# A change to a kernel

A Trainium2 kernel in raw Bass. Each change is traced through the code before it is run; then its result is given, and at the end why.

## The inputs

The reference program's inputs, by name, type and shape:

~~~text
L0_attn_x: float32 [2, 1024, 256]
L0_attn_wq: float32 [2048, 256]
L0_attn_wk: float32 [2048, 256]
L0_attn_wv: float32 [2048, 256]
L0_attn_wo: float32 [256, 2048]
L0_attn_q_norm_w: float32 [128]
L0_attn_k_norm_w: float32 [128]
L0_attn_rope_cos: float32 [256, 64]
L0_attn_rope_sin: float32 [256, 64]
L0_ffn_gate_w: float32 [32, 256]
L0_ffn_w_gate_up: float32 [32, 256, 352]
L0_ffn_w_down: float32 [32, 176, 256]
L0_ffn_ws_gate_up: float32 [256, 704]
L0_ffn_ws_down: float32 [352, 256]
~~~

## The kernel

This version passes the check below. Parts that the changes do not touch are left out, as marked.

~~~python
import numpy as np
import concourse.bass as bass
from concourse import mybir
from concourse.alu_op_type import AluOpType as ALU
from contextlib import ExitStack
F32 = mybir.dt.float32
F32R = mybir.dt.float32r
BF16 = mybir.dt.bfloat16
I32 = mybir.dt.int32
ACT = mybir.ActivationFunctionType
AX = mybir.AxisListType.X
P = 128
BLK = P // 32
B, T, D = 2, 1024, 256
H, DH = 16, 128
N = B * T
NT = N // P
TT = T // P
KC = D // P
CAP = 50.0
RMS_EPS, LN_EPS = 1e-6, 1e-5
E, G, TOPG, TOPK, C = 32, 8, 3, 6, 48
EG = E // G
FI = 176
FH = FI // 2
SI = 2 * FI
SFC = [(0, 128), (128, 128), (256, 96)]
ROUTE_SCALE = 16.0
LANE = 64
PAIRS = E // 2
WR = 8
XD = D + E
ACCR = N + P
ROUNDS = C // 8
NEG = -3.0e38
POS = 3.0e38
SR = 2
RING = TT
COLS = [T - P * j for j in range(TT)]
AT = [sum(COLS[:j]) for j in range(TT)]
PJ = 6
UNIT_ORDER = "q0 q1 k0 k1 ss sums op0 op1 v0 op2 op3 v1".split()
BEHIND = {"sums", "op0", "op1", "op2", "op3"}
PROLOGUE = "q0 q1 k0 k1 v0 v1 ss".split()
def units(b, old=True, new=True):
    return [(b, k) for k in UNIT_ORDER if (old if k in BEHIND else new)]
UNITS_FIRST = units(0, old=False) + units(1)
UNITS_HEAD = units(0) + units(1)
UNITS_LAST = units(0) + units(1, new=False)
UNITS_TAIL = units(0, new=False)
BASE1 = len(PROLOGUE) + len(UNITS_FIRST)
BASE_TAIL = BASE1 + (H - 2) * len(UNITS_HEAD) + len(UNITS_LAST)
UNITS_ALL = BASE_TAIL + len(UNITS_TAIL)
class Head:
    def __init__(self, h, kind):
        self.h = h
        self.first, self.last = kind == "first", kind == "last"
        self.units = {"first": UNITS_FIRST, "middle": UNITS_HEAD, "last": UNITS_LAST, "tail": UNITS_TAIL}[kind]
        self.base = {"first": len(PROLOGUE), "tail": BASE_TAIL}.get(kind, (h - 1) * len(UNITS_HEAD) + BASE1)
        self.parity = {"first": len(PROLOGUE), "tail": BASE_TAIL}.get(kind, BASE1) % 2
    def unit(self, b, k):
        n = self.units.index((b, k))
        return self.base + n + 1, PJ + (self.parity + n) % 2
CONSTS = 4
PADS = 12
SHARED_UNITS = N // 512 * len(SFC)
SHARED_FIRST = 5
SHARED_SECOND = 7
SHARED_THIRD = 8
def block_kernel(nc, x, xT_d, wqkv_d, wo_d, qn, kn, cos_d, sin_d, gw_d, wgu_d, wd_d, wsgu_d, wsd_d, out):
    rq_d = nc.dram_tensor("rq_rows", (B, T), F32, kind="Internal").ap()
    x1_d = nc.dram_tensor("x1_rows", (ACCR, XD), F32, kind="Internal").ap()
    acc_d = nc.dram_tensor("acc_rows", (2 * ACCR, D), F32, kind="Internal").ap()
    ctx = ExitStack()
    with ctx:
        def sb(name, shape, dt=F32):
            return ctx.enter_context(nc.sbuf_tensor(name, shape, dt))
        def sem(name):
            return ctx.enter_context(nc.semaphore(name))
# ... lines 80 to 88 left out
        def asb(name, shape, dt=F32):
            return att.enter_context(nc.sbuf_tensor(name, shape, dt))
        def pair(name, shape):
            return asb(name + "_hi", shape, F32R), asb(name + "_lo", shape, F32R)
        xT = pair("xT", [P, KC, N])
        xraw = asb("xraw", [P, KC, N])
        wraw = asb("wraw", [P, 2, KC, DH])
        wqk = pair("wqk", [P, 2, KC, DH])
        wv = asb("wv", [P, KC, DH])
        woraw = asb("woraw", [P, D])
        wo = pair("wo", [P, D])
        praw = asb("praw", [P, sum(COLS)])
        prob = pair("prob", [P, sum(COLS)])
        pacc = asb("pacc", [P, T])
        qraw = asb("qraw", [P, T])
        qhat = pair("qhat", [P, B, T])
        kT = pair("kT", [P, B, T])
        vS = pair("vS", [P, B, T])
        oT = pair("oT", [P, T])
        qsq = asb("qsq", [P, T])
        ksq = asb("ksq", [P, T])
        rqB = qsq
        sqT = asb("sqT", [P, 2 * 32 * TT])
        var = asb("var", [P, B, 2 * TT])
        rstd = asb("rstd", [P, B, 2 * TT])
        rsum = asb("rsum", [P, B, TT])
        sumT = asb("sumT", [P, 32 * TT])
        ghead = asb("ghead", [P, H])
        gcur = asb("gcur", [P, 1])
        gtmp = asb("gtmp", [P, 4, H])
        nrm = asb("nrm", [P, 3, 1])
        att.close()
        wgu = sb("wgu", [P, WR, 2, KC, 2 * FI])
        wd = sb("wd", [FH, WR, 2, 2, D])
        xg = sb("xg", [P, PAIRS, XD])
        gwT = sb("gwT", [P, KC, E])
        wsgu = sb("wsgu", [P, KC, 2 * SI])
        wsd = sb("wsd", [P, 3, D])
        silu_s = sb("silu_s", [P, SR, 512])
# ... lines 128 to 147 left out
        def rsb(name, shape, dt=F32):
            return route.enter_context(nc.sbuf_tensor(name, shape, dt))
# ... lines 150 to 164 left out
        x1T = shared.enter_context(nc.sbuf_tensor("x1T", [P, KC, N], F32))
        actS = shared.enter_context(nc.sbuf_tensor("actS", [P, 3, N], F32))
# ... lines 167 to 169 left out
        ps = ctx.enter_context(nc.psum_tensor("ps", [P, 8, 512], F32))
# ... lines 171 to 176 left out
        wohi_done, wolo_done = sem("wohi_done"), sem("wolo_done")
        pj_done, pj_free = sem("pj_done"), sem("pj_free")
        kvhi_done, qsq_done, ksq_done = sem("kvhi_done"), sem("qsq_done"), sem("ksq_done")
        folded, rsum_done = sem("folded"), sem("rsum_done")
        rq_done, rk_done, rq_out, rqB_in = sem("rq_done"), sem("rk_done"), sem("rq_out"), sem("rqB_in")
        qf_done, qhi_done, qlo_done = sem("qf_done"), sem("qhi_done"), sem("qlo_done")
        s_ready, tanh_done, exp_done = sem("s_ready"), sem("tanh_done"), sem("exp_done")
        mask_done, phi_done, plo_done = sem("mask_done"), sem("phi_done"), sem("plo_done")
        pacc_done, pv_done = sem("pacc_done"), sem("pv_done")
        ohi_done, o_evac = sem("ohi_done"), sem("o_evac")
        wv_free = sem("wv_free")
# ... lines 188 to 217 left out
        def _(sp):
# ... lines 219 to 225 left out
            def rq_broadcast(step, b):
                sp.wait_ge(rq_done, step + 1)
                sp.dma_start(rq_d[b].rearrange("(p j) -> p j", p=P), rstd[:, b, 0:TT]).then_inc(rq_out, 16)
                sp.wait_ge(rq_out, step * 16 + 16)
                sp.dma_start(rqB[:, :], rq_d[b:b + 1, :].to_broadcast([P, T])).then_inc(rqB_in, 16)
            sp.wait_ge(zeros_set, 1)
            zero = pacc[:, :]
            rows = acc_d.rearrange("(p r) d -> p (r d)", p=P)
            for c0 in range(0, 2 * ACCR // P * D, T):
# ... lines 235 to 247 left out
            rq_broadcast(H * B - 1, 1)
            sp.wait_ge(pj_free, UNITS_ALL)
            sp.dma_start(gwT[:, :, :], gw_d.rearrange("(c p) e -> p c e", p=P)).then_inc(moe_in, 16)
            sp.dma_start(wsgu[:, :, :], wsgu_d.rearrange("(c p) f -> p c f", p=P)).then_inc(moe_in, 16)
            for c, (f0, fn) in enumerate(SFC):
                sp.dma_start(wsd[0:fn, c, :], wsd_d[f0:f0 + fn, :]).then_inc(moe_in, 16)
            def expert_weights(p):
                sp.dma_start(wgu[:, p % WR], wgu_v[:, 2 * p:2 * p + 2]).then_inc(ew_in[p % WR], 16)
                sp.dma_start(wd[:, p % WR], wd_v[:, 2 * p:2 * p + 2]).then_inc(ew_in[p % WR], 16)
# ... lines 257 to 274 left out
        def _(pe):
            mm = nc.tensor.matmul
            pe.sem_inc(pv_done, RING)
            def mm3(out_, left, right, start, stop):
                mm(out_, left[0], right[0], start=start, stop=False)
                mm(out_, left[0], right[1], start=False, stop=False)
                return mm(out_, left[1], right[0], start=False, stop=stop)
            def of(pair_, *at_):
                return tuple(t[at_] for t in pair_)
            ALL = slice(None)
            def open_unit(count):
                if not isinstance(count, int) or count > 2:
                    pe.wait_ge(pj_free, count - 2)
            def project(what, b, count, bank_no):
                open_unit(count)
                bank = ps[:, bank_no, :]
                half = int(what[1])
                if what[0] in "qk":
                    m, t0 = "qk".index(what[0]), b * T + 512 * half
                    for c in range(KC):
                        last = mm3(bank, of(wqk, ALL, m, c, ALL), of(xT, ALL, c, slice(t0, t0 + 512)), c == 0, c == KC - 1)
                else:
                    for j in range(4):
# ... lines 298 to 301 left out
            def strip_sums(bank_no, c0, by_strip):
                for g in range(BLK):
                    last = mm(ps[32 * g:32 * g + 32, bank_no, c0:c0 + 32 * TT].rearrange("p (j r) -> p j r", r=32), ones[:, :],
                              by_strip[:, g], start=True, stop=True, tile_position=(0, 32 * g))
                return last
            def strips(row):
                return row.rearrange("p (j g r) -> p g j r", g=BLK, r=32)
            def sums_of_squares(step, count, bank_no):
                open_unit(count)
                pe.wait_ge(qsq_done, step + 1)
                strip_sums(bank_no, 0, qsq[:, :].rearrange("p (g j r) -> p g j r", g=BLK, r=32))
                pe.wait_ge(ksq_done, step * 2 + 2)
                strip_sums(bank_no, 32 * TT, strips(ksq[:, :])).then_inc(pj_done, 1)
            def scores(s, b, j):
                pe.wait_ge(tanh_done, s * TT + (1 if j == 0 else j))
                buf = ps[:, 2 * (j % 2):2 * (j % 2) + 2, :].rearrange("p k n -> p (k n)")
                for t0, t1 in ([(P * j, 512), (512, T)] if j < 4 else [(P * j, T)]):
                    last = mm3(buf[:, t0:t1], of(kT, ALL, b, slice(P * j, P * j + P)), of(qhat, ALL, b, slice(t0, t1)), True, True)
                last.then_inc(s_ready, 1)
            def values(s, b, j):
                if j == 0:
                    pe.wait_ge(o_evac, s + 1)
                pe.wait_ge(plo_done, s * TT + j + 1 + RING)
                o = ps[:, 4:6, :].rearrange("p k n -> p (k n)")
                for t0, t1 in ([(P * j, 512), (512, T)] if j < 4 else [(P * j, T)]):
                    last = mm3(o[:, t0:t1], of(vS, ALL, b, slice(P * j, P * j + P)), of(prob, ALL, slice(AT[j] + t0 - P * j, AT[j] + t1 - P * j)),
                               j == 0, (j == 3 and t1 == 512) or j == TT - 1)
                last.then_inc(pv_done, 1)
            def sums(s, b, count, bank_no):
                open_unit(count)
                pe.wait_ge(pacc_done, (s + 1) * TT + RING)
                strip_sums(bank_no, 0, strips(pacc[:, :])).then_inc(pj_done, 1)
            def out_proj(s, b, u, count, bank_no):
                open_unit(count)
                if u == 0:
                    pe.wait_ge(o_evac, s + 2)
                for i in range(2):
                    t0 = P * (2 * u + i)
                    last = mm3(ps[:, bank_no, D * i:D * i + D], of(oT, ALL, slice(t0, t0 + P)), of(wo, ALL, ALL), True, True)
                last.then_inc(pj_done, 1)
# ... lines 342 to 352 left out
            def step(hd, b, old=True, new=True):
                h, s = hd.h, hd.h * B + b
                if new:
                    if b == 1:
                        pe.wait_ge(wlo_done, h + 2)
                    project("q0", 1 - b, *hd.unit(b, "q0"))
                    project("q1", 1 - b, *hd.unit(b, "q1"))
                if old:
                    values(s - 1, 1 - b, 3)
                pe.wait_ge(qlo_done, s + 1)
                scores(s, b, 0)
                if new:
                    project("k0", 1 - b, *hd.unit(b, "k0"))
                if old:
                    values(s - 1, 1 - b, 4)
                if new:
                    project("k1", 1 - b, *hd.unit(b, "k1"))
                scores(s, b, 1)
                if old:
                    values(s - 1, 1 - b, 5)
                    values(s - 1, 1 - b, 6)
                    values(s - 1, 1 - b, 7)
                if new:
                    sums_of_squares(s + 1, *hd.unit(b, "ss"))
                scores(s, b, 2)
                scores(s, b, 3)
                if old:
                    sums(s - 1, 1 - b, *hd.unit(b, "sums"))
                    if b == 1:
                        pe.wait_ge(wolo_done, h + 1)
                    out_proj(s - 1, 1 - b, 0, *hd.unit(b, "op0"))
                scores(s, b, 4)
                if old:
                    out_proj(s - 1, 1 - b, 1, *hd.unit(b, "op1"))
                scores(s, b, 5)
                if new:
                    if b == 1:
                        pe.wait_ge(wv_in, (h + 2) * 16)
                    project("v0", 1 - b, *hd.unit(b, "v0"))
                if old:
                    out_proj(s - 1, 1 - b, 2, *hd.unit(b, "op2"))
                values(s, b, 0)
                if old:
                    out_proj(s - 1, 1 - b, 3, *hd.unit(b, "op3"))
                if new:
                    project("v1", 1 - b, *hd.unit(b, "v1"))
                values(s, b, 1)
                scores(s, b, 6)
                scores(s, b, 7)
                values(s, b, 2)
# ... lines 403 to 416 left out
            def shared_up(n):
                tc, (f0, fn) = n // 3, SFC[n % 3]
                if n >= 2:
                    pe.wait_ge(gu_read, n - 1)
                for u in range(2):
                    for k in range(KC):
                        last = mm(ps[0:fn, 4 + 2 * (n % 2) + u, :], wsgu[:, k, SI * u + f0:SI * u + f0 + fn],
                                  x1T[:, k, 512 * tc:512 * tc + 512], start=k == 0, stop=k == KC - 1)
                last.then_inc(gu_done, 1)
            def route_tokens(b):
                for i in range(TT * b, TT * b + TT):
                    if i % 4 == 0:
                        pe.wait_ge(x1t_read, 2 * (i // 4) + 2)
                    for c in range(KC):
                        last = mm(ps[:, 2, E * i:E * i + E], x1T[:, c, P * i:P * i + P], gwT[:, c, :], start=c == 0, stop=c == KC - 1)
                return last
            for n in range(2 * NT // 4):
                i0, c = 4 * (n // KC), n % KC
# ... lines 435 to 448 left out
            def shared_down(i):
                if i % 4 == 0:
                    pe.wait_ge(act_done, 3 * (i // 4) + 3)
                if i == 0:
                    pe.wait_ge(slot_done, 1)
                if i >= 2:
                    pe.wait_ge(sd_added, i - 1)
                for c, (f0, fn) in enumerate(SFC):
                    last = mm(ps[:, 2 + i % 2, 0:D], actS[0:fn, c, P * i:P * i + P], wsd[0:fn, c, :], start=c == 0, stop=c == 2)
                last.then_inc(sd_done, 1)
# ... lines 459 to 478 left out
            def slots_turned(n):
                q, c = n // KC, n % KC
                if c == 0:
                    pe.wait_ge(xg_in[q], 16 * 4)
                if n >= 2:
                    pe.wait_ge(xbt_read, n - 1 if n < 2 * KC else n)
                for r in range(4):
                    last = nc.tensor.transpose(ps[:, n % 2 if n < 2 * KC else 1, P * r:P * r + P], xg[:, 4 * q + r, P * c:P * c + P], ident[:, :])
                last.then_inc(xbt_done, 1)
            def gate_up(p):
                pe.wait_ge(ew_in[p % WR], 32 * (p // WR) + 32)
                pe.wait_ge(xbt_read, KC * (p // 4) + KC)
                if p == 0:
                    pe.wait_ge(gu_read, SHARED_UNITS)
                if p >= 2:
                    pe.wait_ge(eact_done, p - 1)
                for c in range(KC):
                    for u in range(2):
                        last = mm(ps[LANE * u:LANE * u + LANE, 4 + p % 2, 0:2 * FI], xbT[:, c, P * p + LANE * u:P * p + LANE * u + LANE],
                                  wgu[:, p % WR, u, c, :], start=c == 0, stop=c == KC - 1, tile_position=(0, LANE * u))
                last.then_inc(egu_done, 1)
            def turn_act(p):
                pe.wait_ge(eact_done, p + 1)
                if p == 0:
                    pe.wait_ge(xbt_read, 2 * KC)
                else:
                    pe.wait_ge(et_read, p)
                for f in range(2):
                    last = nc.tensor.transpose(ps[0:FH, 0, P * f:P * f + P],
                                               actE[:, p % 2, FH * f:FH * f + FH], ident[:, :])
                last.then_inc(et_done, 1)
            def expert_down(p):
                pe.wait_ge(et_read, p + 1)
                if p >= 2:
                    pe.wait_ge(ey_evac, p - 1)
                for f in range(2):
                    for u in range(2):
                        last = mm(ps[LANE * u:LANE * u + LANE, 6 + p % 2, 0:D], actT[:, p % 2, f, LANE * u:LANE * u + LANE],
                                  wd[:, p % WR, u, f, :], start=f == 0, stop=f == 1, tile_position=(0, LANE * u))
                last.then_inc(ey_done, 1)
# ... lines 519 to 532 left out
        def _(act):
            act.sem_inc(tanh_done, 1)
            act.dma_start(xraw[:, 1, 0:T], xT_d[P:D, 0:T]).then_inc(xT_in[0], 16)
            for dst_, src_ in ((gtmp[:, 0, :], cos_d), (gtmp[:, 1, :], sin_d), (nrm[:, 0, :], qn), (nrm[:, 1, :], kn)):
                act.dma_start(dst_, src_).then_inc(small_in, 16)
            def copy_hi(dst, src):
                return nc.scalar.activation(dst, src, ACT.Copy)
            for b in range(B):
                act.wait_ge(xT_in[b], 16 * KC)
                copy_hi(xT[0][:, :, b * T:b * T + T], xraw[:, :, b * T:b * T + T]).then_inc(xhi_done, 1)
            def squares_free(step):
                if not (isinstance(step, int) and step == 0):
                    act.wait_ge(folded, step)
            def projected(what, b, step, count, bank_no):
                act.wait_ge(pj_done, count)
                bank = ps[:, bank_no, :]
                cols = slice(512 * int(what[1]), 512 * int(what[1]) + 512)
                if what[0] == "k":
                    squares_free(step)
                    nc.scalar.activation(ksq[:, cols], bank, ACT.Square).then_inc(ksq_done, 1)
                copy_hi((kT if what[0] == "k" else vS)[0][:, b, cols], bank).then_inc(kvhi_done, 1)
            for n, what in enumerate(PROLOGUE):
                if what[0] in "kv":
                    projected(what, 0, 0, n + 1, PJ + n % 2)
            def tanh(s, b, j):
                t = s * TT + j
                act.wait_ge(s_ready, t + 1)
                if j == 0:
                    act.wait_ge(rk_done, s + 1)
                act.wait_ge(pacc_done, t + (2 if j == 0 else 1))
                act.wait_ge(plo_done, t + 1)
                buf = ps[:, 2 * (j % 2):2 * (j % 2) + 2, :].rearrange("p k n -> p (k n)")
                nc.scalar.activation(praw[:, AT[j]:AT[j] + COLS[j]], buf[:, P * j:T], ACT.Tanh,
                                     scale=rstd[:, b, TT + j:TT + j + 1]).then_inc(tanh_done, 1)
            def exp(s, j):
                act.wait_ge(tanh_done, s * TT + j + 2)
                tile = praw[:, AT[j]:AT[j] + COLS[j]]
                nc.scalar.activation(tile, tile, ACT.Exp, scale=CAP).then_inc(exp_done, 1)
            def hi(s, j):
                act.wait_ge(mask_done, s * TT + j + 1)
                act.wait_ge(pv_done, s * TT + j + 1)
                copy_hi(prob[0][:, AT[j]:AT[j] + COLS[j]], praw[:, AT[j]:AT[j] + COLS[j]]).then_inc(phi_done, 1)
            def output_hi(s):
                act.wait_ge(pv_done, s * TT + TT + RING)
                copy_hi(oT[0][:, :], ps[:, 4:6, :].rearrange("p k n -> p (k n)")).then_inc(ohi_done, 1)
            def step(hd, b, old=True, new=True):
                h, s = hd.h, hd.h * B + b
                if old:
                    hi(s - 1, 7)
                tanh(s, b, 0)
                if new:
                    projected("k0", 1 - b, s + 1, *hd.unit(b, "k0"))
                    projected("k1", 1 - b, s + 1, *hd.unit(b, "k1"))
                tanh(s, b, 1)
                if old:
                    output_hi(s - 1)
                exp(s, 0)
                exp(s, 1)
                tanh(s, b, 2)
                tanh(s, b, 3)
                hi(s, 0)
                hi(s, 1)
                exp(s, 2)
                exp(s, 3)
                if new:
                    projected("v0", 1 - b, s + 1, *hd.unit(b, "v0"))
                tanh(s, b, 4)
                hi(s, 2)
                exp(s, 4)
                tanh(s, b, 5)
                hi(s, 3)
                exp(s, 5)
                if new:
                    projected("v1", 1 - b, s + 1, *hd.unit(b, "v1"))
                tanh(s, b, 6)
                hi(s, 4)
                exp(s, 6)
                tanh(s, b, 7)
                hi(s, 5)
                exp(s, 7)
                hi(s, 6)
            first, last = Head(0, "first"), Head(H - 1, "last")
            step(first, 0, old=False)
            step(first, 1)
            with act.Fori(1, H - 1) as h:
                for b in range(B):
                    step(Head(h, "middle"), b)
            step(last, 0)
            step(last, 1, new=False)
            s = B * H
            hi(s - 1, 7)
            output_hi(s - 1)
            act.wait_ge(pj_free, UNITS_ALL)
            for n in range(2 * NT // 4):
                act.wait_ge(x1t_done, n + 1)
                nc.scalar.activation(x1T[:, n % KC, 512 * (n // KC):512 * (n // KC) + 512], ps[:, n % 2, :], ACT.Copy).then_inc(x1t_read, 1)
            def shared_halves(n):
                fn = SFC[n % 3][1]
                act.wait_ge(gu_done, n + 1)
                if n >= SR:
                    act.wait_ge(act_done, n - SR + 1)
                nc.scalar.activation(silu_s[0:fn, n % SR, :], ps[0:fn, 4 + 2 * (n % 2), :], ACT.Silu)
                nc.scalar.activation(up_s[0:fn, n % SR, :], ps[0:fn, 5 + 2 * (n % 2), :], ACT.Copy).then_inc(gu_read, 1)
            for n in range(2):
                shared_halves(n)
            act.wait_ge(diff_done, 1)
            nc.scalar.activation(wts[:, :, :], wts[:, :, :], ACT.Exp).then_inc(e_done, 1)
            for n in range(2, SHARED_UNITS):
                shared_halves(n)
            def expert_silu(p):
                act.wait_ge(egu_done, p + 1)
                if p >= 2:
                    act.wait_ge(eact_done, p - 1)
                nc.scalar.activation(silE[:, p % 2, :], ps[:, 4 + p % 2, 0:FI], ACT.Silu).then_inc(esil_done, 1)
            def expert_out(p):
                act.wait_ge(ey_done, p + 1)
                if p >= 4:
                    act.wait_ge(added, 16 * (p - 3))
                for u in range(2):
                    rows = slice(LANE * u, LANE * u + LANE)
                    ins = nc.scalar.activation(ye[rows, p % 4, :], ps[rows, 6 + p % 2, 0:D], ACT.Copy,
                                               scale=xg[rows, p, D + 2 * p + u:D + 2 * p + u + 1])
                ins.then_inc(ey_evac, 1)
# ... lines 656 to 660 left out
            for i in range(NT):
                act.wait_ge(nmr_done, i + 1)
                nc.scalar.activation(accA[:, i, :], yacc[:, i, :], ACT.Identity, bias=nmr[:, i:i + 1], scale=lnr[:, i:i + 1]).then_inc(norm_done, 1)
                act.wait_ge(norm_done, i + 1)
                act.dma_start(out_v[:, i, :], accA[:, i, :]).then_inc(out_done, 16)
        @block.gpsimd
        def _(pool):
            nc.gpsimd.memset(ones[:, :], 1.0).then_inc(consts, 1)
            nc.gpsimd.memset(mhalf[:, :], -0.5).then_inc(consts, 1)
            nc.gpsimd.memset(ident[:, :], 0.0).then_inc(consts, 1)
            nc.gpsimd.memset(pacc[:, :], 0.0).then_inc(zeros_set, 1)
            pool.wait_ge(consts, 3)
            nc.gpsimd.affine_select(out=ident[:, :], in_=ident[:, :], compare_op=ALU.not_equal, fill=1.0, base=0,
                                    pattern=[[1, P]], channel_multiplier=-1).then_inc(consts, 1)
            pool.wait_ge(consts, CONSTS)
            pool.wait_ge(g_done, 5)
            def square_queries(step, count):
                if not (isinstance(step, int) and step == 0):
                    pool.wait_ge(qf_done, step)
                pool.wait_ge(pj_free, count)
                q = qraw[:, :].rearrange("p (g r j) -> p g j r", g=BLK, r=32)
                nc.gpsimd.tensor_tensor(qsq[:, :].rearrange("p (g j r) -> p g j r", g=BLK, r=32), q, q, ALU.mult).then_inc(qsq_done, 1)
            def rms_queries(b, count):
                pool.wait_ge(pj_free, count)
                nc.gpsimd.tensor_tensor(rstd[:, b, 0:TT], var[:, b, 0:TT], mhalf[:, 0:TT], ALU.pow).then_inc(rq_done, 1)
            def rms_keys(b):
                nc.gpsimd.tensor_tensor(rstd[:, b, TT:2 * TT], var[:, b, TT:2 * TT], mhalf[:, TT:2 * TT], ALU.pow).then_inc(rk_done, 1)
            pool.sem_inc(pacc_done, RING)
            nc.gpsimd.tensor_copy(gcur[:, :], ghead[:, 0:1]).then_inc(gcur_done, 1)
            square_queries(0, PROLOGUE.index("q1") + 1)
            rms_queries(0, PROLOGUE.index("ss") + 1)
            rms_keys(0)
            def mask(s, j):
                t = s * TT + j
                pool.wait_ge(exp_done, t + 1)
                diag = praw[:, AT[j]:AT[j] + P]
                pool.sem_inc(waited, 1)
                nc.gpsimd.affine_select(out=diag, in_=diag, compare_op=ALU.is_ge, fill=0.0, base=0,
                                        pattern=[[1, P]], channel_multiplier=-1).then_inc(mask_done, 1)
            def accumulate(s, j):
                t = s * TT + j
                if j == 0 and not (isinstance(s, int) and s == 0):
                    pool.wait_ge(rsum_done, s)
                pool.wait_ge(mask_done, t + 1)
                raw = praw[:, AT[j]:AT[j] + COLS[j]]
                if j == 0:
                    pool.sem_inc(waited, 1)
                    nc.gpsimd.tensor_copy(pacc[:, 0:P], raw[:, 0:P]).then_inc(pacc_done, 1)
                else:
                    before = praw[:, P:T] if j == 1 else pacc[:, P * j:T]
                    pool.wait_ge(pacc_done, t + RING)
                    nc.gpsimd.tensor_tensor(pacc[:, P * j:T], before, raw, ALU.add).then_inc(pacc_done, 1)
            def next_head_weight(h, s):
                pool.wait_ge(qf_done, s + 1)
                pool.sem_inc(waited, 1)
                nc.gpsimd.tensor_copy(gcur[:, :], ghead[:, bass.ds(h + 1, 1)]).then_inc(gcur_done, 1)
            def step(hd, b, old=True, new=True):
                h, s = hd.h, hd.h * B + b
                if old:
                    mask(s - 1, 6)
                    mask(s - 1, 7)
                if new:
                    square_queries(s + 1, hd.unit(b, "q1")[0])
                if old:
                    for j in range(TT):
                        accumulate(s - 1, j)
                if new:
                    if b == 1:
                        next_head_weight(h, s)
                mask(s, 0)
                mask(s, 1)
                if new:
                    rms_queries(1 - b, hd.unit(b, "ss")[0])
                mask(s, 2)
                mask(s, 3)
                if new:
                    rms_keys(1 - b)
                mask(s, 4)
                mask(s, 5)
            first, last = Head(0, "first"), Head(H - 1, "last")
            pool.wait_ge(zeros_out, 16 * ((2 * ACCR // P * D + T - 1) // T + 1))
            step(first, 0, old=False)
            step(first, 1)
            with pool.Fori(1, H - 1) as h:
                for b in range(B):
                    step(Head(h, "middle"), b)
            step(last, 0)
            step(last, 1, new=False)
            for j in (6, 7):
                mask(B * H - 1, j)
            for j in range(TT):
                accumulate(B * H - 1, j)
            def layernorm_rstd(b):
                pool.wait_ge(var1, b + 1)
                nc.gpsimd.tensor_tensor(lnr[:, TT * b:TT * b + TT], lnv[:, TT * b:TT * b + TT], mhalf[:, 0:TT], ALU.pow).then_inc(rln1, 1)
            layernorm_rstd(0)
            pool.wait_ge(pj_free, UNITS_ALL)
            nc.gpsimd.memset(grp[:, :, G:G + 5], NEG).then_inc(pads, 1)
            nc.gpsimd.memset(mk[:, :, E:E + 2], NEG).then_inc(pads, 1)
            layernorm_rstd(1)
            pool.wait_ge(rln1, 2)
# ... lines 762 to 778 left out
            def shared_product(n):
                c, fn, tc = n % 3, SFC[n % 3][1], n // 3
                pool.wait_ge(gu_read, n + 1)
                nc.gpsimd.tensor_tensor(actS[0:fn, c, 512 * tc:512 * tc + 512], silu_s[0:fn, n % SR, :], up_s[0:fn, n % SR, :],
                                        ALU.mult).then_inc(act_done, 1)
# ... lines 784 to 800 left out
        def _(dve):
            v = nc.vector
            dve.sem_inc(o_evac, 1)
            dve.sem_inc(plo_done, RING)
            def lo_of(dst, x_, hi, done):
                v.tensor_tensor(dst, x_, hi.bitcast(F32), ALU.subtract).then_inc(done, 1)
            ALL = slice(None)
            def split_x(b):
                cols = slice(b * T, b * T + T)
                lo_of(xT[1][:, :, cols], xraw[:, :, cols], xT[0][:, :, cols], xlo_done)
            def split(pair_, at_, src, hi_sem, n, lo_sem):
                v.tensor_copy(pair_[0][at_], src).then_inc(hi_sem, 1)
                dve.wait_ge(hi_sem, n)
                lo_of(pair_[1][at_], src, pair_[0][at_], lo_sem)
            dve.wait_ge(w_in, 16)
            split(wqk, (ALL,) * 4, wraw[:, :, :, :], whi_done, 1, wlo_done)
            dve.wait_ge(xhi_done, 1)
            split_x(0)
            dve.wait_ge(small_in, 64)
            v.tensor_tensor(gtmp[:, 2, :], gtmp[:, 0, :], gtmp[:, 0, :], ALU.mult).then_inc(g_done, 1)
            v.tensor_tensor(gtmp[:, 3, :], gtmp[:, 1, :], gtmp[:, 1, :], ALU.mult).then_inc(g_done, 1)
            v.tensor_tensor(nrm[:, 2, :], nrm[:, 0, :], nrm[:, 1, :], ALU.mult).then_inc(g_done, 1)
            dve.wait_ge(g_done, 3)
            v.tensor_tensor(gtmp[:, 2, :], gtmp[:, 2, :], gtmp[:, 3, :], ALU.add).then_inc(g_done, 1)
            dve.wait_ge(g_done, 4)
            v.tensor_scalar(ghead[:, :], gtmp[:, 2, :], nrm[:, 2, :], DH ** -0.5 / CAP, ALU.mult, ALU.mult).then_inc(g_done, 1)
            dve.wait_ge(xhi_done, 2)
            split_x(1)
            dve.wait_ge(x_in, 16)
            def projected(what, b, step, count, bank_no):
                dve.wait_ge(pj_done, count)
                bank = ps[:, bank_no, :]
                if what == "ss":
                    v.transpose(sqT[:, :], bank).then_inc(folded, 1)
                    dve.wait_ge(folded, step + 1)
                    v.tensor_scalar(var[:, b, :], sqT[:, :].rearrange("p (n r) -> p n r", r=32)[:, :, 0],
                                    1.0 / DH, RMS_EPS, ALU.mult, ALU.add).then_inc(pj_free, 1)
                    return
                cols = slice(512 * int(what[1]), 512 * int(what[1]) + 512)
                if what[0] == "q":
                    if what == "q0" and not (isinstance(step, int) and step == 0):
                        dve.wait_ge(qlo_done, step)
                    v.tensor_copy(qraw[:, cols], bank).then_inc(pj_free, 1)
                    return
                dve.wait_ge(kvhi_done, step * 4 + ["k0", "k1", "v0", "v1"].index(what) + 1)
                dst = kT if what[0] == "k" else vS
                lo_of(dst[1][:, b, cols], bank, dst[0][:, b, cols], pj_free)
            def scale_raw(step):
                dve.wait_ge(rqB_in, step * 16 + 16)
                v.scalar_tensor_tensor(qraw[:, :], qraw[:, :], gcur[:, :], rqB[:, :], ALU.mult, ALU.mult).then_inc(qf_done, 1)
            def split_queries(step, b):
                dve.wait_ge(qf_done, step + 1)
                split(qhat, (ALL, b, ALL), qraw[:, :], qhi_done, step + 1, qlo_done)
            for n, what in enumerate(PROLOGUE):
                projected(what, 0, 0, n + 1, PJ + n % 2)
            dve.wait_ge(gcur_done, 1)
            scale_raw(0)
            split_queries(0, 0)
            def tile(s, j):
                dve.wait_ge(phi_done, s * TT + j + 1)
                n = T - P * j
                lo_of(prob[1][:, AT[j]:AT[j] + n], praw[:, AT[j]:AT[j] + n], prob[0][:, AT[j]:AT[j] + n], plo_done)
            def out_projected(b, u, step, count, bank_no):
                if u == 0:
                    dve.wait_ge(rsum_done, step + 1)
                dve.wait_ge(pj_done, count)
                for i in range(2):
                    y = yacc[:, b * TT + 2 * u + i, :]
                    last = v.scalar_tensor_tensor(y, ps[:, bank_no, D * i:D * i + D], rsum[:, b, 2 * u + i:2 * u + i + 1], y,
                                                  ALU.mult, ALU.add)
                last.then_inc(pj_free, 1)
            def output_lo(s):
                dve.wait_ge(ohi_done, s + 1)
                lo_of(oT[1][:, :], ps[:, 4:6, :].rearrange("p k n -> p (k n)"), oT[0][:, :], o_evac)
            def summed(b, count, bank_no):
                dve.wait_ge(pj_done, count)
                v.transpose(sumT[:, :], ps[:, bank_no, 0:32 * TT]).then_inc(pj_free, 1)
                dve.wait_ge(pj_free, count)
                v.reciprocal(rsum[:, b, :], sumT[:, :].rearrange("p (j r) -> p j r", r=32)[:, :, 0]).then_inc(rsum_done, 1)
            def split_output_weights(hd):
                dve.wait_ge(wo_in, hd.h * 16 + 16)
                if not hd.first:
                    dve.wait_ge(pj_done, hd.unit(0, "op3")[0])
                split(wo, (ALL, ALL), woraw[:, :], wohi_done, hd.h + 1, wolo_done)
            def split_next_weights(hd):
                dve.wait_ge(w_in, hd.h * 16 + 32)
                dve.wait_ge(pj_done, hd.unit(0, "k1")[0])
                split(wqk, (ALL,) * 4, wraw[:, :, :, :], whi_done, hd.h + 2, wlo_done)
            def step(hd, b, old=True, new=True):
                h, s = hd.h, hd.h * B + b
                if b == 1:
                    split_output_weights(hd)
                if new:
                    projected("q0", 1 - b, s + 1, *hd.unit(b, "q0"))
                    projected("q1", 1 - b, s + 1, *hd.unit(b, "q1"))
                if old:
                    tile(s - 1, 4)
                    tile(s - 1, 5)
                    tile(s - 1, 6)
                if old:
                    tile(s - 1, 7)
                if new:
                    projected("k0", 1 - b, s + 1, *hd.unit(b, "k0"))
                    projected("k1", 1 - b, s + 1, *hd.unit(b, "k1"))
                if old:
                    output_lo(s - 1)
                if new:
                    projected("ss", 1 - b, s + 1, *hd.unit(b, "ss"))
                    if b == 0 and not hd.last:
                        split_next_weights(hd)
                if old:
                    summed(1 - b, *hd.unit(b, "sums"))
                    out_projected(1 - b, 0, s - 1, *hd.unit(b, "op0"))
                tile(s, 0)
                if old:
                    out_projected(1 - b, 1, s - 1, *hd.unit(b, "op1"))
                tile(s, 1)
                if new:
                    projected("v0", 1 - b, s + 1, *hd.unit(b, "v0"))
                if old:
                    out_projected(1 - b, 2, s - 1, *hd.unit(b, "op2"))
                tile(s, 2)
                if old:
                    out_projected(1 - b, 3, s - 1, *hd.unit(b, "op3"))
                if new:
                    if b == 1:
                        dve.wait_ge(gcur_done, h + 2)
                    scale_raw(s + 1)
                tile(s, 3)
                if new:
                    projected("v1", 1 - b, s + 1, *hd.unit(b, "v1"))
                    if b == 0:
                        dve.sem_inc(wv_free, 1)
                    split_queries(s + 1, 1 - b)
            first, last = Head(0, "first"), Head(H - 1, "last")
            step(first, 0, old=False)
            step(first, 1)
            with dve.Fori(1, H - 1) as h:
# ... lines 939 to 943 left out
            def counted(ins):
                steps[0] += 1
                ins.then_inc(dstep, 1)
            def settle():
                dve.wait_ge(dstep, steps[0])
            def tile_stats(i0, i1):
                for i in range(i0, i1):
                    counted(v.bn_stats(stats[:, i, :], yacc[:, i, :]))
            def layernorm_stats(b):
                settle()
                for i in range(TT * b, TT * b + TT):
                    counted(v.bn_aggr(mv[:, i, :], stats[:, i, :]))
                settle()
                v.tensor_scalar(lnv[:, TT * b:TT * b + TT], mv[:, TT * b:TT * b + TT, 1], LN_EPS, None, ALU.add).then_inc(var1, 1)
            def normalise(i):
                return v.tensor_scalar(yacc[:, i, :], yacc[:, i, :], mv[:, i, 0:1], lnr[:, i:i + 1], ALU.subtract, ALU.mult)
            end, s = Head(H, "tail"), B * H
            dve.wait_ge(pj_free, last.unit(1, "op3")[0])
            for n, j in enumerate((4, 5, 6, 7)):
                tile(s - 1, j)
                tile_stats(TT * n // 4, TT * (n + 1) // 4)
            output_lo(s - 1)
            layernorm_stats(0)
            summed(1, *end.unit(0, "sums"))
            for u in range(4):
                out_projected(1, u, s - 1, *end.unit(0, f"op{u}"))
            dve.wait_ge(pj_free, UNITS_ALL)
            for b in range(B):
                if b:
# ... lines 973 to 1020 left out
            def first_eight(dst, keys):
                for r in range(ROUNDS):
                    counted(v.max(dst[:, 8 * r:8 * r + 8], keys[r % 2]))
                    settle()
                    if r + 1 < ROUNDS:
                        counted(v.match_replace(keys[1 - r % 2], dst[:, 8 * r:8 * r + 8], keys[r % 2], -1.0))
                        settle()
# ... lines 1028 to 1043 left out
            def slots_turned(n):
                q, c = n // KC, n % KC
                dve.wait_ge(xbt_done, n + 1)
                v.tensor_copy(xbT[:, c, 512 * q:512 * q + 512], ps[:, n % 2 if n < 2 * KC else 1, :]).then_inc(xbt_read, 1)
            def product(p):
                dve.wait_ge(esil_done, p + 1)
                if p >= 2:
                    dve.wait_ge(et_done, p - 1)
                v.tensor_tensor(actE[:, p % 2, :], silE[:, p % 2, :], ps[:, 4 + p % 2, FI:2 * FI], ALU.mult).then_inc(eact_done, 1)
            def turned(p):
                dve.wait_ge(et_done, p + 1)
                if p >= 2:
                    dve.wait_ge(ey_done, p - 1)
                v.tensor_copy(actT[:, p % 2].rearrange("f k s -> f (k s)"), ps[0:FH, 0, 0:2 * P]).then_inc(et_read, 1)
            def add_shared(i):
                dve.wait_ge(sd_done, i + 1)
                v.tensor_tensor(yacc[:, i, :], yacc[:, i, :], ps[:, 2 + i % 2, 0:D], ALU.add).then_inc(sd_added, 1)
# ... lines 1061 to 1074 left out
            for k in range(NT // 2 + 1):
                two = slice(2 * k, 2 * k + 2)
                if k < NT // 2:
                    dve.wait_ge(acc_in[k], 32)
                    counted(v.tensor_tensor(yacc[:, two, :], yacc[:, two, :], accA[:, two, :], ALU.add))
                if k:
                    was = slice(2 * k - 2, 2 * k)
                    dve.wait_ge(rln2, k)
                    for i in range(2 * k - 2, 2 * k):
# ... lines 1084 to 1095 left out
def kernel(**inputs):
# ... lines 1097 to 1100 left out
    def heads(w):
        return w.reshape(H, DH, KC, P).transpose(0, 3, 2, 1)
    wqkv = np.stack([heads(a["L0_attn_wq"]), heads(a["L0_attn_wk"]), heads(a["L0_attn_wv"])], axis=2)
    wo = a["L0_attn_wo"].reshape(D, H, DH).transpose(1, 2, 0)
    def rope(t):
        return np.repeat(t[:H], 2, axis=1).T
    arrays = {
        "x": x, "xT": x.T, "wqkv": wqkv, "wo": wo,
# ... lines 1109 to 1115 left out
    for name, arr in arrays.items():
        arr = np.ascontiguousarray(arr)
        feed[f"in_{name}"] = arr
        args.append(nc.dram_tensor(f"in_{name}", arr.shape, mybir.dt.from_np(arr.dtype), kind="ExternalInput").ap())
    args.append(nc.dram_tensor("out_0", (N, D), F32, kind="ExternalOutput").ap())
    block_kernel(nc, *args)
    r = run(nc, [feed], core_ids=[0])
    return r.results[0]["out_0"].reshape(B, T, D)
~~~

## The check

Each version is built for the chip and then run in the instruction-level simulator with its race detector on. The run must end, and the outputs must be finite and agree with the reference within bounds. A version can fail by a data race, a semaphore race, a deadlock, NaN or inf, wrong values, a read of memory that it has not written, or a refusal by the build. The simulator fills memory that was never written with NaN and refuses most reads of bytes that still belong to an earlier tile.

## Change 1, to the kernel above

~~~diff
--- before.py
+++ after.py
@@ -38,6 +38,9 @@
 RING = TT
 COLS = [T - P * j for j in range(TT)]
 AT = [sum(COLS[:j]) for j in range(TT)]
+def raw_at(b, j):
+    at = AT[j] if j or not b else sum(COLS)
+    return slice(at, at + COLS[j])
 PJ = 6
 UNIT_ORDER = "q0 q1 k0 k1 ss sums op0 op1 v0 op2 op3 v1".split()
 BEHIND = {"sums", "op0", "op1", "op2", "op3"}
@@ -97,7 +100,7 @@
         wv = asb("wv", [P, KC, DH])
         woraw = asb("woraw", [P, D])
         wo = pair("wo", [P, D])
-        praw = asb("praw", [P, sum(COLS)])
+        praw = asb("praw", [P, sum(COLS) + T])
         prob = pair("prob", [P, sum(COLS)])
         pacc = asb("pacc", [P, T])
         qraw = asb("qraw", [P, T])
@@ -112,10 +115,10 @@
         var = asb("var", [P, B, 2 * TT])
         rstd = asb("rstd", [P, B, 2 * TT])
         rsum = asb("rsum", [P, B, TT])
-        sumT = asb("sumT", [P, 32 * TT])
+        sumT = sqT[:, 0:32 * TT]
         ghead = asb("ghead", [P, H])
         gcur = asb("gcur", [P, 1])
-        gtmp = asb("gtmp", [P, 4, H])
+        gtmp = praw[:, sum(COLS):sum(COLS) + 4 * H].rearrange("p (k h) -> p k h", h=H)
         nrm = asb("nrm", [P, 3, 1])
         att.close()
         wgu = sb("wgu", [P, WR, 2, KC, 2 * FI])
@@ -559,26 +562,29 @@
                 act.wait_ge(s_ready, t + 1)
                 if j == 0:
                     act.wait_ge(rk_done, s + 1)
-                act.wait_ge(pacc_done, t + (2 if j == 0 else 1))
+                if j:
+                    act.wait_ge(pacc_done, t + 1)
+                elif not (isinstance(s, int) and s == 0):
+                    act.wait_ge(pacc_done, t + 2 - TT)
                 act.wait_ge(plo_done, t + 1)
                 buf = ps[:, 2 * (j % 2):2 * (j % 2) + 2, :].rearrange("p k n -> p (k n)")
-                nc.scalar.activation(praw[:, AT[j]:AT[j] + COLS[j]], buf[:, P * j:T], ACT.Tanh,
+                nc.scalar.activation(praw[:, raw_at(b, j)], buf[:, P * j:T], ACT.Tanh,
                                      scale=rstd[:, b, TT + j:TT + j + 1]).then_inc(tanh_done, 1)
-            def exp(s, j):
+            def exp(s, b, j):
                 act.wait_ge(tanh_done, s * TT + j + 2)
-                tile = praw[:, AT[j]:AT[j] + COLS[j]]
+                tile = praw[:, raw_at(b, j)]
                 nc.scalar.activation(tile, tile, ACT.Exp, scale=CAP).then_inc(exp_done, 1)
-            def hi(s, j):
+            def hi(s, b, j):
                 act.wait_ge(mask_done, s * TT + j + 1)
                 act.wait_ge(pv_done, s * TT + j + 1)
-                copy_hi(prob[0][:, AT[j]:AT[j] + COLS[j]], praw[:, AT[j]:AT[j] + COLS[j]]).then_inc(phi_done, 1)
+                copy_hi(prob[0][:, AT[j]:AT[j] + COLS[j]], praw[:, raw_at(b, j)]).then_inc(phi_done, 1)
             def output_hi(s):
                 act.wait_ge(pv_done, s * TT + TT + RING)
                 copy_hi(oT[0][:, :], ps[:, 4:6, :].rearrange("p k n -> p (k n)")).then_inc(ohi_done, 1)
             def step(hd, b, old=True, new=True):
                 h, s = hd.h, hd.h * B + b
                 if old:
-                    hi(s - 1, 7)
+                    hi(s - 1, 1 - b, 7)
                 tanh(s, b, 0)
                 if new:
                     projected("k0", 1 - b, s + 1, *hd.unit(b, "k0"))
@@ -586,31 +592,31 @@
                 tanh(s, b, 1)
                 if old:
                     output_hi(s - 1)
-                exp(s, 0)
-                exp(s, 1)
+                exp(s, b, 0)
+                exp(s, b, 1)
                 tanh(s, b, 2)
                 tanh(s, b, 3)
-                hi(s, 0)
-                hi(s, 1)
-                exp(s, 2)
-                exp(s, 3)
+                hi(s, b, 0)
+                hi(s, b, 1)
+                exp(s, b, 2)
+                exp(s, b, 3)
                 if new:
                     projected("v0", 1 - b, s + 1, *hd.unit(b, "v0"))
                 tanh(s, b, 4)
-                hi(s, 2)
-                exp(s, 4)
+                hi(s, b, 2)
+                exp(s, b, 4)
                 tanh(s, b, 5)
-                hi(s, 3)
-                exp(s, 5)
+                hi(s, b, 3)
+                exp(s, b, 5)
                 if new:
                     projected("v1", 1 - b, s + 1, *hd.unit(b, "v1"))
                 tanh(s, b, 6)
-                hi(s, 4)
-                exp(s, 6)
+                hi(s, b, 4)
+                exp(s, b, 6)
                 tanh(s, b, 7)
-                hi(s, 5)
-                exp(s, 7)
-                hi(s, 6)
+                hi(s, b, 5)
+                exp(s, b, 7)
+                hi(s, b, 6)
             first, last = Head(0, "first"), Head(H - 1, "last")
             step(first, 0, old=False)
             step(first, 1)
@@ -620,7 +626,7 @@
             step(last, 0)
             step(last, 1, new=False)
             s = B * H
-            hi(s - 1, 7)
+            hi(s - 1, 1, 7)
             output_hi(s - 1)
             act.wait_ge(pj_free, UNITS_ALL)
             for n in range(2 * NT // 4):
@@ -690,24 +696,24 @@
             square_queries(0, PROLOGUE.index("q1") + 1)
             rms_queries(0, PROLOGUE.index("ss") + 1)
             rms_keys(0)
-            def mask(s, j):
+            def mask(s, b, j):
                 t = s * TT + j
                 pool.wait_ge(exp_done, t + 1)
-                diag = praw[:, AT[j]:AT[j] + P]
+                diag = praw[:, raw_at(b, j)][:, 0:P]
                 pool.sem_inc(waited, 1)
                 nc.gpsimd.affine_select(out=diag, in_=diag, compare_op=ALU.is_ge, fill=0.0, base=0,
                                         pattern=[[1, P]], channel_multiplier=-1).then_inc(mask_done, 1)
-            def accumulate(s, j):
+            def accumulate(s, b, j):
                 t = s * TT + j
                 if j == 0 and not (isinstance(s, int) and s == 0):
                     pool.wait_ge(rsum_done, s)
                 pool.wait_ge(mask_done, t + 1)
-                raw = praw[:, AT[j]:AT[j] + COLS[j]]
+                raw = praw[:, raw_at(b, j)]
                 if j == 0:
                     pool.sem_inc(waited, 1)
                     nc.gpsimd.tensor_copy(pacc[:, 0:P], raw[:, 0:P]).then_inc(pacc_done, 1)
                 else:
-                    before = praw[:, P:T] if j == 1 else pacc[:, P * j:T]
+                    before = praw[:, raw_at(b, 0)][:, P:T] if j == 1 else pacc[:, P * j:T]
                     pool.wait_ge(pacc_done, t + RING)
                     nc.gpsimd.tensor_tensor(pacc[:, P * j:T], before, raw, ALU.add).then_inc(pacc_done, 1)
             def next_head_weight(h, s):
@@ -717,26 +723,26 @@
             def step(hd, b, old=True, new=True):
                 h, s = hd.h, hd.h * B + b
                 if old:
-                    mask(s - 1, 6)
-                    mask(s - 1, 7)
+                    mask(s - 1, 1 - b, 6)
+                    mask(s - 1, 1 - b, 7)
                 if new:
                     square_queries(s + 1, hd.unit(b, "q1")[0])
                 if old:
                     for j in range(TT):
-                        accumulate(s - 1, j)
+                        accumulate(s - 1, 1 - b, j)
                 if new:
                     if b == 1:
                         next_head_weight(h, s)
-                mask(s, 0)
-                mask(s, 1)
+                mask(s, b, 0)
+                mask(s, b, 1)
                 if new:
                     rms_queries(1 - b, hd.unit(b, "ss")[0])
-                mask(s, 2)
-                mask(s, 3)
+                mask(s, b, 2)
+                mask(s, b, 3)
                 if new:
                     rms_keys(1 - b)
-                mask(s, 4)
-                mask(s, 5)
+                mask(s, b, 4)
+                mask(s, b, 5)
             first, last = Head(0, "first"), Head(H - 1, "last")
             pool.wait_ge(zeros_out, 16 * ((2 * ACCR // P * D + T - 1) // T + 1))
             step(first, 0, old=False)
@@ -747,9 +753,9 @@
             step(last, 0)
             step(last, 1, new=False)
             for j in (6, 7):
-                mask(B * H - 1, j)
+                mask(B * H - 1, 1, j)
             for j in range(TT):
-                accumulate(B * H - 1, j)
+                accumulate(B * H - 1, 1, j)
             def layernorm_rstd(b):
                 pool.wait_ge(var1, b + 1)
                 nc.gpsimd.tensor_tensor(lnr[:, TT * b:TT * b + TT], lnv[:, TT * b:TT * b + TT], mhalf[:, 0:TT], ALU.pow).then_inc(rln1, 1)
@@ -831,6 +837,8 @@
                 dve.wait_ge(pj_done, count)
                 bank = ps[:, bank_no, :]
                 if what == "ss":
+                    if not isinstance(step, int) or step > 2:
+                        dve.wait_ge(rsum_done, step - 2)
                     v.transpose(sqT[:, :], bank).then_inc(folded, 1)
                     dve.wait_ge(folded, step + 1)
                     v.tensor_scalar(var[:, b, :], sqT[:, :].rearrange("p (n r) -> p n r", r=32)[:, :, 0],
@@ -856,10 +864,10 @@
             dve.wait_ge(gcur_done, 1)
             scale_raw(0)
             split_queries(0, 0)
-            def tile(s, j):
+            def tile(s, b, j):
                 dve.wait_ge(phi_done, s * TT + j + 1)
                 n = T - P * j
-                lo_of(prob[1][:, AT[j]:AT[j] + n], praw[:, AT[j]:AT[j] + n], prob[0][:, AT[j]:AT[j] + n], plo_done)
+                lo_of(prob[1][:, AT[j]:AT[j] + n], praw[:, raw_at(b, j)], prob[0][:, AT[j]:AT[j] + n], plo_done)
             def out_projected(b, u, step, count, bank_no):
                 if u == 0:
                     dve.wait_ge(rsum_done, step + 1)
@@ -874,6 +882,7 @@
                 lo_of(oT[1][:, :], ps[:, 4:6, :].rearrange("p k n -> p (k n)"), oT[0][:, :], o_evac)
             def summed(b, count, bank_no):
                 dve.wait_ge(pj_done, count)
+                dve.wait_ge(pj_free, count - 1)
                 v.transpose(sumT[:, :], ps[:, bank_no, 0:32 * TT]).then_inc(pj_free, 1)
                 dve.wait_ge(pj_free, count)
                 v.reciprocal(rsum[:, b, :], sumT[:, :].rearrange("p (j r) -> p j r", r=32)[:, :, 0]).then_inc(rsum_done, 1)
@@ -894,11 +903,11 @@
                     projected("q0", 1 - b, s + 1, *hd.unit(b, "q0"))
                     projected("q1", 1 - b, s + 1, *hd.unit(b, "q1"))
                 if old:
-                    tile(s - 1, 4)
-                    tile(s - 1, 5)
-                    tile(s - 1, 6)
-                if old:
-                    tile(s - 1, 7)
+                    tile(s - 1, 1 - b, 4)
+                    tile(s - 1, 1 - b, 5)
+                    tile(s - 1, 1 - b, 6)
+                if old:
+                    tile(s - 1, 1 - b, 7)
                 if new:
                     projected("k0", 1 - b, s + 1, *hd.unit(b, "k0"))
                     projected("k1", 1 - b, s + 1, *hd.unit(b, "k1"))
@@ -911,22 +920,22 @@
                 if old:
                     summed(1 - b, *hd.unit(b, "sums"))
                     out_projected(1 - b, 0, s - 1, *hd.unit(b, "op0"))
-                tile(s, 0)
+                tile(s, b, 0)
                 if old:
                     out_projected(1 - b, 1, s - 1, *hd.unit(b, "op1"))
-                tile(s, 1)
+                tile(s, b, 1)
                 if new:
                     projected("v0", 1 - b, s + 1, *hd.unit(b, "v0"))
                 if old:
                     out_projected(1 - b, 2, s - 1, *hd.unit(b, "op2"))
-                tile(s, 2)
+                tile(s, b, 2)
                 if old:
                     out_projected(1 - b, 3, s - 1, *hd.unit(b, "op3"))
                 if new:
                     if b == 1:
                         dve.wait_ge(gcur_done, h + 2)
                     scale_raw(s + 1)
-                tile(s, 3)
+                tile(s, b, 3)
                 if new:
                     projected("v1", 1 - b, s + 1, *hd.unit(b, "v1"))
                     if b == 0:
@@ -960,7 +969,7 @@
             end, s = Head(H, "tail"), B * H
             dve.wait_ge(pj_free, last.unit(1, "op3")[0])
             for n, j in enumerate((4, 5, 6, 7)):
-                tile(s - 1, j)
+                tile(s - 1, 1, j)
                 tile_stats(TT * n // 4, TT * (n + 1) // 4)
             output_lo(s - 1)
             layernorm_stats(0)
~~~

### Trace

1. Diff, in order.
- `raw_at(b, j)`: column range in `praw`. For j=0 and b=1 it starts at `sum(COLS)`; otherwise at `AT[j]`.
- `praw` grows by T=1024 columns. `sumT` becomes `sqT[:, 0:256]`. `gtmp` becomes 64 columns at the head of the new `praw` part.
- ACT: `tanh` at j=0 waits `pacc_done` at `t + 2 - TT`, and has no such wait at literal s=0. `exp`, `hi` take b.
- Pool: `mask`, `accumulate` take b.
- DVE: `tile` takes b. `projected("ss")` gains a `rsum_done` wait, and `summed` gains `pj_free >= count - 1`.

2. Numbers. COLS = 1024, 896, ..., 128; the sum is 4608. AT[7]=4480, and 4480+128=4608. So b=0,j=0 holds 0:1024, j=1..7 hold 1024:4608 for both b, and b=1,j=0 holds 4608:5632, the exact end of `praw`. No ranges overlap. In `tile`, n = T-P*j equals COLS[j], so shapes agree.

3. Does every user pick the same slot? In a step, current calls pass b and old calls pass `1 - b` with s-1; batch alternates with s, so 1-b is the batch of s-1. The endings (`hi(s - 1, 1, 7)`, `mask(B * H - 1, 1, j)`, `accumulate(B * H - 1, 1, j)`, `tile(s - 1, 1, j)`) name s-1=31, which has b=1. `before = praw[:, raw_at(b, 0)][:, P:T]` follows the slot. All agree. Lines 939 to 943 of the DVE loop are left out; `step` keeps its signature.

4. Is `tanh(s, b, 0)` ordered after the last readers of its slot? These are users of s-2. `pacc_done` starts at RING=8, and `accumulate(s', j)` brings it to 8+8s'+j+1. The j=1 addition is the last accumulate to read the j=0 tile (`before`). For s'=s-2 that gives 8s-6, and the wait is 8s+2-8 = 8s-6: exact. At s=2 it is 10, reached by `accumulate(0, 1)`. At s=31 it is 242 = 8+8*29+2. At s=1 it is 2, met by the RING increment; the b=1 slot had no earlier score. Pool additions are chained by `pool.wait_ge(pacc_done, t + RING)`, so the count is not met out of order.
The other readers: `tile(s-2, 0)` lies below `plo_done >= t + 1`, which means `tile(s-1, 0)`. `mask(s-2, 0)` comes before `hi(s-2, 0)` by `mask_done`, which comes before that tile by `phi_done`. The slot is free.

5. What else did the removed stronger wait hold back? It kept `tanh(s, 0)` behind `accumulate(s-1, 1)`, which now reads the other slot. Instructions after it on ACT: `projected("k0")` writes `ksq` behind `folded >= s+1`, and `kT[0][:, 1-b]` behind `pj_done`, issued by PE after `scores(s-1, ...)`; the Trainium skill's TensorE page says matmuls complete in program order. `tanh(s, 1)` still waits `pacc_done >= t+1` with t=8s+1, which is `accumulate(s-1, 1)`, so `exp(s, 0)` is no earlier than that either. Scale input `rstd` is still guarded by `rk_done >= s+1`. The PSUM buffer is guarded by `s_ready`. Nothing leaned on it.

6. Can the weaker wait hang? It asks for an earlier count than before on every trip; the s=0 removal asks for nothing. No new cycle through ACT.

7. `gtmp` inside `praw` 4608:4672. The writers are ACT DMAs at the start, and DVE reads wait `small_in >= 64`. DVE then writes `gtmp[:, 2]`, `gtmp[:, 3]`, and the last reader makes `ghead` with the fifth `g_done`. First overwrite: `tanh(1, 1, 0)`, since s=0 touches only 0:4608. It waits `rk_done >= 2`; Pool increments that after `pool.wait_ge(g_done, 5)`, so the DVE reads are over. The bytes are written under the `gtmp` name before they are read, and `tanh` covers all 1024 columns of the slot before `exp` reads them.

8. `sumT` over `sqT`, forward direction. `projected("ss")` ends with `tensor_scalar` reading `sqT`, incrementing `pj_free`. Does `summed` writing columns 0:256 wait for that read to end? In UNIT_ORDER `sums` follows `ss`, so `count - 1` is the `ss` unit. Are `pj_free` increments in unit order? All come from DVE, whose step issues q0 q1 k0 k1 ss sums op0 op1 v0 op2 op3 v1: same order. The count reaches `count - 1` only with all earlier increments, so the read is finished. On the first step `old=False` gives no sums; its 7 units are followed by the full list. In the last step with b=1 the unit before `sums` is v1 of b=0, already issued on DVE; in the tail it is `op3`, already awaited. No hang.

9. Reverse direction: `reciprocal` of a `summed`, then the next `ss` transpose. At step s the `ss` has step=s+1, and the latest `summed` on DVE, in step s-1, served s-2 and left `rsum_done` at s-1. The wait is step-2 = s-1: exact. Literal cases: step 0 and 1 have no sums behind them; step 2 (s=1) runs before the first `summed` in that step. In the loop s starts at 2, so the wait is at least 1. In last(0), step 31 waits 29, left by the `summed` of s'=28. The increment is already issued earlier on DVE, so it cannot hang. Two `summed` with no `ss` between (last b=0, b=1, tail) are separated by `out_projected`'s `rsum_done >= step + 1`.

10. Space: +4096 -1024 -256 = +2816 bytes per partition. Printed attention buffers sum to 48036 words before, 192144 bytes; now 194960. Outside them, `yacc` is 16384, `ident` 512, `ones` 128 from its 32 output rows, and `mhalf` at least 64: 212048 against about 208 KiB. That leaves about 800 bytes. `stats`, `mv`, `lnv`, `lnr`, if also persistent, take about 640, which still leaves some 100. Lines 80 to 88 are left out, so the total is not closed; the reclaimed `gtmp` and `sumT` are just what this sum needs.

11. After `att.close()` the later buffers overlay shifted ones. `gwT` and its neighbours load behind `pj_free >= UNITS_ALL`, after all users of `praw`, `pacc`, `sqT`. Where `stats` sits is not printed.

12. Operands: SBUF fp32 slices of the same kind as before, all on the free dimension; chained slices and rearranges on access patterns occur elsewhere (`buf[:, t0:t1]`). Legal for ACT, Pool and DVE.

13. Weighing: no printed line gives a fault. The riskiest new access is the early `tanh(s, b, 0)` into a slot used by s-2, closed by `act.wait_ge(pacc_done, t + 2 - TT)` with `plo_done >= t + 1`. The remaining doubt is space, a refusal by the build, with some 100 bytes to spare by the estimate. The forecast is a pass.

Verdict before the run: it passes the check (chance of passing: 87 in 100).

### Result

The version passed the check. It also gave the right result on a Trainium2 chip.

## Why change 1 passed

A near version failed with a data race:

~~~text
RaceCondition: Single-core race (core 0)
WRITE(sqT) without proper synchronization with prior op READ(sqT) which is DVE instruction #50, but this WRITE is only synchronized with DVE instructions through #49.
Prior Instruction I-3615 : DVE TensorScalarPtr wait:S[folded]>=3 out=[dt.float32@var_set:[[32, 128], [1, 16]]] in=[dt.float32@sqT_set:[[512, 128], [32, 16]], 0.0078125, 0.000001] op0=AluOpType.mult reverse0=False op1=AluOpType.add reverse1=False apply_transpose=False is_tensor_scalar_addr=False is_scalar_tensor_tensor=False is_tensor_tensor_scan=False negate_second_output=False  update:S[pj_free]++1
[cut]
~~~

From that version to this one:

~~~diff
--- before.py
+++ after.py
@@ -838,4 +838,6 @@
                 bank = ps[:, bank_no, :]
                 if what == "ss":
+                    if not isinstance(step, int) or step > 2:
+                        dve.wait_ge(rsum_done, step - 2)
                     v.transpose(sqT[:, :], bank).then_inc(folded, 1)
                     dve.wait_ge(folded, step + 1)
@@ -881,4 +883,5 @@
             def summed(b, count, bank_no):
                 dve.wait_ge(pj_done, count)
+                dve.wait_ge(pj_free, count - 1)
                 v.transpose(sumT[:, :], ps[:, bank_no, 0:32 * TT]).then_inc(pj_free, 1)
                 dve.wait_ge(pj_free, count)
~~~

The easiest place to break is `sumT = sqT[:, 0:32 * TT]`. Within one DVE step, `projected("ss")` ends with a `tensor_scalar` that reads `sqT`, and `summed` then transposes into columns 0:256 of the same tile. `dve.wait_ge(pj_free, count - 1)` orders them: `ss` is the unit before `sums`, and that `tensor_scalar` increments `pj_free`.

The near version lacked this line. Its message names the read I-3615, which waits `folded>=3`: the `ss` with step 2, in `step(first, 1)`. The writer is not named. It is likely the `summed` transpose, the next DVE write of `sqT`. Without the line, PE's `open_unit` covers only `pj_free >= count - 2`, which stops before `ss`, and the `folded` wait covers only the transpose in front of the read. In the kernel before, `sumT` had its own bytes.

The other added wait, `rsum_done >= step - 2`, was already met on DVE: `out_projected` at u=0 waits `rsum_done >= step + 1`, in step s-1 the value s-1, and the next `ss` asks for the same s-1.

The rule comes from the code and the message: a tile shared on DVE needs a wait or an explicit drain between read and write, even on one engine. The near version on a chip: not run.

The trace in hindsight. The forecast was right. Step 8 decided it: it asked whether `summed` waits for the `tensor_scalar` that reads `sqT`, and closed that with `count - 1` and the unit order. The recounts agree: 8s-6 in step 4, the `rsum_done` wait of s-1 in step 9, and 48036 words and 194960 bytes in step 10. Step 9 did not note that `out_projected` already meets its wait.

Step 10 rested on left-out lines and on guessed sizes for the buffers there; the passing build settles that they fit. Step 11 left the place of `stats` open, and the simulator run met no race there. Step 13 ranked the early `tanh(s, b, 0)` as riskiest, while the near failure lay in the `sumT` alias.

To carry over. When two scratch tiles used by one engine are merged into one, check for each write that a wait, direct or through another engine, or an explicit drain covers the last read of the old contents; a wait on the transpose before that read is not enough.
